# A change to a kernel

A Trainium2 kernel in raw Bass. Each change is traced through the code before it is run; then its result is given, and at the end why.

## The inputs

From the reference program:

~~~python
kernel_name = 'mk_gnn_preln_d2_gnn_r8_b230d1'
~~~

The reference program's inputs, by name, type and shape:

~~~text
x: float32 [6250, 256]
src: int32 [100000]
dst: int32 [100000]
edge_type_64: int32 [100000]
L0_gnn_w_in: float32 [256, 256]
L0_gnn_b_in: float32 [256]
L0_gnn_ln1_g: float32 [2, 256]
L0_gnn_ln1_b: float32 [2, 256]
L0_gnn_ln2_g: float32 [2, 256]
L0_gnn_ln2_b: float32 [2, 256]
L0_gnn_wq: float32 [2, 256, 256]
L0_gnn_bq: float32 [2, 256]
L0_gnn_wk: float32 [2, 256, 256]
L0_gnn_bk: float32 [2, 256]
L0_gnn_wv: float32 [2, 256, 256]
L0_gnn_bv: float32 [2, 256]
L0_gnn_wo: float32 [2, 256, 256]
L0_gnn_bo: float32 [2, 256]
L0_gnn_w1: float32 [2, 256, 1024]
L0_gnn_b1: float32 [2, 1024]
L0_gnn_w2: float32 [2, 1024, 256]
L0_gnn_b2: float32 [2, 256]
L1_gnn_query_emb: float32 [256]
L1_gnn_Wq: float32 [256, 256]
L1_gnn_bq: float32 [256]
L1_gnn_Wk: float32 [256, 256]
L1_gnn_bk: float32 [256]
L1_gnn_Wv: float32 [256, 256]
L1_gnn_bv: float32 [256]
L1_gnn_rel_w: float32 [64, 64]
L1_gnn_Wo: float32 [256, 256]
L1_gnn_bo: float32 [256]
L1_gnn_gamma: float32 [256]
L1_gnn_beta: float32 [256]
~~~

## The kernel

This version passes the check below. Parts that the changes do not touch are left out, as marked.

~~~python
from contextlib import ExitStack, nullcontext
import numpy as np
import concourse.bass as bass
from concourse import mybir
F32 = mybir.dt.float32
I32 = mybir.dt.int32
BF16 = mybir.dt.bfloat16
ALU = mybir.AluOpType
ACT = mybir.ActivationFunctionType
AX_X = mybir.AxisListType.X
P = 128
N = 6250
# ... lines 13 to 15 left out
NB = -(-N // P)
# ... lines 17 to 19 left out
HB = 16
EP = -(-E // P // HB) * HB
EPAD = EP * P
CH = 4
CPS = 6
W = CH * CPS
KMAX = NB + E // W
TYPES = 64
# ... lines 28 to 39 left out
LATER_AT = 41
# ... lines 41 to 44 left out
DEPTH = 3
# ... lines 46 to 57 left out
class Passed:
    def __init__(self, eng, semaphore, by=1):
        self.eng, self.semaphore, self.by = eng, semaphore, by
        self.count = eng.alloc_register()
        eng.reg_mov(self.count, 0)
    def wait(self):
        self.eng.reg_add(self.count, self.count, self.by)
        self.eng.wait_ge(self.semaphore, self.eng.snap(self.count, min_val=1))
def pick(eng, which, do, choices=(0, 1)):
    if isinstance(which, int):
# ... lines 68 to 79 left out
def build(nc, x, src, dst, edge_type_64, w, out):
    with ExitStack() as ctx:
        def sb(name, shape, dt=F32):
            return ctx.enter_context(nc.sbuf_tensor(name, shape, dt))
# ... lines 84 to 102 left out
        used = [0]
# ... lines 104 to 118 left out
        block_row = sb("block_row", [1, NB * 2], I32)
# ... lines 120 to 150 left out
        sm = sb("sm", [P, (W + 1) * 8])
        mrun = sb("mrun", [P, 8])
        zrun = sb("zrun", [P, 8])
        rz = sb("rz", [P, 8])
        prod = sb("prod", [P, D])
        acc = sb("acc", [P, D])
        zold = sb("zold", [P, 8])
        acc_scaled = sb("acc_scaled", [P, D])
        agg = sb("agg", [P, D])
        deg_rank = sb("deg_rank", [P, NB])[:]
        window_later = sb("window_later", [P, 2 * W], I32)
        window_at_later = sb("window_at_later", [P, 1], I32)
        round_at = sb("round_at", [P, 2])
        round_step = sb("round_step", [P, 2])
        node_at = sb("node_at", [P, RING], I32)
        valid = sb("valid", [P, W])
        index_f = sb("index_f", [P, W])
        aggT = sb("aggT", [P, KD, P])
        h1 = sb("h1", [P, D])
        xna = sb("xna", [P, D])
        xnaT = sb("xnaT", [P, KD, P])
        xnb = sb("xnb", [P, D])
        xnbT = sb("xnbT", [P, KD, P])
        bns = sb("bns", [P, 2, 6])
        mv = sb("mv", [P, 2, 2])
# ... lines 176 to 181 stand in the diff
        ps_w = pb("ps_w", [P, 512])
        ps_acc = pb("ps_acc", [P, 512])
        ps_big = pb("ps_big", [P, 2, 512])
        ps_kv = pb("ps_kv", [P, 512])[:]
        ps_q = pb("ps_q", [P, 512])
        ps_query = ps_q[:, 0:D]
        ps_types = ps_kv[0:W, 0:P // 2].bitcast(BF16)
        ps_pairs = [ps_w[:], ps_kv, ps_w[:]]
        ps_rel = [ps_big[:, 0, :], ps_big[:, 1, :], ps_kv]
        dst_i = carve(EP, I32)
        lo_i = carve(EP, I32)
        hi_i = carve(EP, I32)
        lo_b = carve(EP, BF16)
        hi_b = carve(EP, BF16)
        iota_b = carve(P, BF16)
        iota_rows = carve(P * HB, BF16).rearrange("p (n t) -> p n t", t=HB)
        oh_lo = [carve(P * HB, BF16).rearrange("p (n t) -> p n t", t=HB) for _ in range(2)]
        oh_hi = [carve(NB * HB, BF16).rearrange("p (n t) -> p n t", t=HB) for _ in range(2)]
        EW = EP + W
        edge_i = carve(2 * EW, I32)
        window_sb = [carve(HB * 2 * W, I32).rearrange("p (t w) -> p t w", w=2 * W) for _ in range(2)]
        below = carve(P)
        below_b = carve(P, BF16)
        ones_f = carve(P)
        ones_b = carve(P, BF16)
# ... lines 207 to 214 left out
        before = carve(CLASSES * NB)
# ... lines 216 to 281 left out
        def bias_load(at, row):
            return bias_rest[at // D:at // D + 1, :], row.rearrange("(a n) -> a n", a=1)
# ... lines 284 to 325 left out
        class Blocks:
            def __init__(self, eng):
                self.eng = eng
                self.chunks = eng.alloc_register()
                self.rounds = eng.alloc_register()
                eng.reg_mov(self.chunks, 0)
                eng.reg_mov(self.rounds, 0)
            def next(self, b):
                def word(c, lo, hi):
                    sl = slice(2 * b + c, 2 * b + c + 1) if isinstance(b, int) else bass.ds(2 * b + c, 1)
                    return self.eng.value_load(block_row[0:1, sl], min_val=lo, max_val=hi)
                last, earlier = word(0, 1, CPS), word(1, 0, KMAX)
                before = [self.eng.snap(reg, min_val=0, max_val=most)
                          for reg, most in ((self.chunks, KMAX * CPS), (self.rounds, KMAX))]
                self.eng.reg_add(self.chunks, self.chunks, earlier * CPS + last)
                self.eng.reg_add(self.rounds, self.rounds, earlier + 1)
                return last, before[0], earlier, before[1]
        class Later:
            def __init__(self, eng):
                self.eng = eng
                self.rounds = eng.alloc_register()
                eng.reg_mov(self.rounds, 0)
            def next(self, b):
                at = 2 * b + 1
                sl = slice(at, at + 1) if isinstance(b, int) else bass.ds(at, 1)
                earlier = self.eng.value_load(block_row[0:1, sl], min_val=0, max_val=KMAX - NB)
                before = self.eng.snap(self.rounds, min_val=0, max_val=KMAX - NB)
                self.eng.reg_add(self.rounds, self.rounds, earlier)
                return earlier, before
        def later_number(q):
            return nc.s_assert_within(q, 0, KMAX - NB - 1, skip_runtime_bounds_check_because="all rounds but the blocks' first are at most one per W edges")
        def round_number(k):
            return nc.s_assert_within(k, 0, KMAX - 1, skip_runtime_bounds_check_because="a block has a round per W edges of its fullest node at most")
        def behind(b, lag):
            return nc.s_assert_within(b - lag, 0, NB - 1 - lag, skip_runtime_bounds_check_because="runs only where b is at least the lag")
        def one(parity):
            return slice(parity, parity + 1) if isinstance(parity, int) else bass.ds(parity, 1)
        def flat(ap):
            return ap.rearrange("p a n -> p (a n)")
        def exists(b):
            return not isinstance(b, int) or 0 <= b < NB
# ... lines 367 to 373 left out
        def deviations(done):
            nc.scalar.activation(sd[:], mv[:, :, 1], ACT.Sqrt, bias=eps_col[:]).then_inc(done, 1)
# ... lines 376 to 379 left out
        def deviation(n, done):
            nc.scalar.activation(sd[:, n:n + 1], mv[:, n, 1:2], ACT.Sqrt, bias=eps_col[:]).then_inc(done, 1)
# ... lines 382 to 389 left out
        def bias(to, at):
            nc.tensor.matmul(to, ones_rows[:], bias_parts[:, at:at + to.shape[-1]], start=True, stop=False)
        def project(to, ofT, wt, at, cols=(0, D)):
            a, z = cols
            bias(to, at + a)
# ... lines 395 to 401 left out
        with nc.Block() as block:
            @block.sync
            def _(sp):
                def load_x(i):
                    rows = N - (NB - 1) * P if isinstance(i, int) and i == NB - 1 else P
                    if not isinstance(i, int) or i >= RING:
                        sp.wait_ge(p_xna, i - RING + 1)
                        settle(sp)
                    if not isinstance(i, int) or i:
                        sp.wait_ge(p_x, 16 * i)
                        settle(sp)
                    at = slice(i * P, i * P + rows) if isinstance(i, int) else bass.ds(i * P, P)
                    sp.dma_start(flat(x_in[0:rows, one(i % RING), :]), x[at, :]).then_inc(p_x, 16)
                def store_record(i):
                    sp.wait_ge(p_rec, i + 1)
                    if not isinstance(i, int) or i:
                        sp.wait_ge(p_recst, 32 * i)
                        settle(sp)
                    at = slice(i * P, (i + 1) * P) if isinstance(i, int) else bass.ds(i * P, P)
                    sp.dma_start(kv_dram[0][at, :], part(i, 0, 2)).then_inc(p_recst, 16)
                    sp.dma_start(rec_by_node[at, :], part(i, 0, 4)).then_inc(p_recst, 16)
# ... lines 423 to 432 left out
                def store_later(j):
                    earlier, before_j = later.next(j)
                    with sp.If(earlier > 0):
                        with sp.Fori(0, earlier) as r:
                            q = later_number(before_j + r)
                            sp.wait_ge(p_slot, q + 1)
                            sp.dma_start(slot_index[bass.ds(q + NB, 1)].rearrange("a p w -> p (a w)"),
                                         flat(idx[:, one(q % 2), :])).then_inc(p_slotst, 16)
                            sp.dma_start(slot_meta[bass.ds(q + NB, 1)].rearrange("a p w -> p (a w)"),
# ... lines 442 to 484 left out
                sp.dma_start(block_row[:], block_table.rearrange("(a b) c -> a (b c)", a=1)).then_inc(t_row, 16)
# ... lines 486 to 494 left out
                for t in range(LATER_AT + 5, NB + 5):
                    iteration(t)
                    if t < LATER_AT + 7:
                        at = (t - LATER_AT) * 7
                        with sp.Fori(at, at + 7) as j:
# ... lines 500 to 509 left out
            def _(pool):
                def gather_later(earlier):
                    with pool.If(earlier > 0):
                        with pool.Fori(0, earlier):
                            asked.wait()
                            settle(pool)
                            pool.indirect_dma_start(
                                window_later[:], None, windows, bass.IndirectOffsetOnAxis(ap=window_at_later[:], axis=0),
# ... lines 518 to 524 left out
                for b in range(NB):
                    pool.indirect_dma_start(node_table, bass.IndirectOffsetOnAxis(ap=rank_i[:, b:b + 1], axis=0),
# ... lines 527 to 532 left out
                for b in range(NB):
                    pool.indirect_dma_start(
                        window_i[:, b, :], None, windows, bass.IndirectOffsetOnAxis(ap=node_rank[:, b, 1:2], axis=0),
# ... lines 536 to 540 left out
                with pool.Fori(0, NB) as j:
                    earlier, _ = later.next(j)
                    gather_later(earlier)
            @block.vector
            def _(dve):
                step = Steps(dve, t_step)
                def prepare():
# ... lines 548 to 554 left out
                    nc.vector.memset(eps_col[:], EPS)
# ... lines 556 to 578 left out
                def onehots(c, u):
                    if not isinstance(c, int) or c >= 2:
                        dve.wait_ge(t_hist, c - 1)
                        settle(dve)
                    at = bass.ds(c * HB, HB) if not isinstance(c, int) else slice(c * HB, (c + 1) * HB)
                    nc.vector.tensor_tensor(oh_lo[u], iota_rows, lo_b[:, at].unsqueeze(1).broadcast_to([P, P, HB]),
                                            ALU.is_equal)
                    nc.vector.tensor_tensor(oh_hi[u], iota_rows[:, 0:NB, :],
                                            hi_b[:, at].unsqueeze(1).broadcast_to([P, NB, HB]),
# ... lines 588 to 656 left out
                def block_sizes():
# ... lines 658 to 666 left out
                    ceil_div(b0[:, 3:4], b0[:, 2:3], CPS)
                    step(nc.vector.tensor_scalar(b0[:, 4:5], b0[:, 3:4], -1.0, -float(CPS), ALU.add, ALU.mult))
# ... lines 669 to 681 left out
                def later_rounds(j):
                    earlier, before_j = later.next(j)
                    with dve.If(earlier > 0):
                        first_of_block = Steps(dve, p_roundat, dve.snap(blocks_with_later, min_val=0))
# ... lines 686 to 707 left out
                def clear_slots(i):
                    nc.vector.tensor_copy(kv[:, bass.ds(i * 8, 8), :].rearrange("p a (z d) -> p (a z) d", d=D),
                                          zeros_b[:].unsqueeze(1).broadcast_to([P, 16, D]))
                def iteration(t):
# ... lines 712 to 721 left out
                    if exists(t - 2):
                        if not isinstance(t, int) or t - 2 >= RING:
# ... lines 724 to 782 left out
            def _(act):
# ... lines 784 to 787 left out
                def windows_of(c, u):
                    if not isinstance(c, int) or c >= 2:
                        act.wait_ge(t_winst[u], 16 * ((c - u) // 2))
                        settle(act)
                    for n in range(2):
                        at = edge_i[:, bass.ds(n * EW + c * HB, 1) if not isinstance(c, int) else
                                    slice(n * EW + c * HB, n * EW + c * HB + 1)]
                        at = bass.AP(tensor=at.tensor, offset=at.offset, ap=[at.ap[0], [1, HB], [1, W]])
                        ins = nc.scalar.copy(window_sb[u][:, :, n * W:(n + 1) * W], at)
                    ins.then_inc(t_win, 1)
                def iteration(t):
# ... lines 799 to 806 left out
                    if exists(t):
                        act.wait_ge(p_vara, t + 1)
                        deviation(0, p_sda)
                    if exists(t - 2):
                        act.wait_ge(p_varb, t - 1)
                        deviation(1, p_sdb)
# ... lines 813 to 825 left out
                for n, a in enumerate((src, edge_type_64)):
                    act.dma_start(edge_i[:, n * EW:(n + 1) * EW],
                                  bass.AP(tensor=a.tensor, offset=0, ap=[[EP, P], [1, EW]])).then_inc(t_ld_edges, 16)
# ... lines 829 to 848 left out
            def _(pe):
# ... lines 850 to 871 left out
                def iteration(t, counted=lambda: None):
                    if exists(t - 4):
                        pe.wait_ge(p_tbT, t - 3)
                        if not isinstance(t, int) or t >= 5:
# ... lines 876 to 886 left out
                    if exists(t - 1):
                        pe.wait_ge(p_taT, t)
                        if not isinstance(t, int) or t >= 2:
# ... lines 890 to 923 left out
        moved_by_dma = ("idx", "meta", *(f"kv{c}" for c in range(CPS)), "rec", "recx", "recst", "scat", "wload", "nodes")
        between = {name: sem(name) for name in (
            "mul", "score", "relk", "to_exp", "exped", "scaled", "weighted", "summed", "acc", "agg", "round", "start",
            "norm", "residual", "second", "scale1", "scale2", "aggT", "aggTs", "w", "var1", "sd1", "var2", "sd2", "rs1", "xn1", "xT1", "xTs1", "f1", "g", "f2", "rs2", "xn2", "xT2", "xTs2", "qkv", "recq", "types", "typesT", "typesTs", "pairs", "away", "onehot", "relp", "relrow", "outx", "last",
# ... lines 928 to 930 left out
        for l in range(3):
            H = HEADS[l]
# ... lines 933 to 943 left out
            kv_sem = [s[f"kv{c}"] for c in range(CPS)]
# ... lines 945 to 948 left out
            def last_round(counts):
                last, chunks_before, earlier, rounds_before = counts
                return (round_number(rounds_before + earlier), chunks_before + earlier * CPS, last)
            def iterate(eng, iteration, peeled=DEPTH, whole=NB - 1 if typed else NB):
                for b in range(peeled):
                    iteration(b)
                with eng.Fori(peeled, whole) as b:
                    iteration(b)
                for b in range(whole, NB + DEPTH):
                    iteration(b)
            def last_block(b):
                return isinstance(b, int) and b == NB - 1
            def next_round(k):
                return round_number(k + 1)
            def earlier_rounds(eng, counts, do):
                _, chunks_before, earlier, rounds_before = counts
                with eng.If(earlier > 0):
                    with eng.Fori(0, earlier) as j:
                        do(round_number(rounds_before + j), chunks_before + j * CPS, CPS)
                    eng.nop()
            with nc.Block() as block:
                @block.sync
                def _(sp):
# ... lines 972 to 1013 left out
                    def store_record(b):
                        recorded.wait()
                        settle(sp)
                        with sp.If(b >= 1) if not isinstance(b, int) else nullcontext():
# ... lines 1018 to 1023 left out
                    blocks = Blocks(sp)
                    with sp.Fori(0, NB) as b:
# ... lines 1026 to 1030 left out
                        _, _, earlier, rounds_before = blocks.next(b)
# ... lines 1032 to 1045 left out
                def _(pool):
                    summed, recorded = Passed(pool, s["summed"]), Passed(pool, s["recq"])
                    scattered = Passed(pool, s["scat"], 16)
                    def scatter(b):
                        def do(u):
# ... lines 1051 to 1054 left out
                            pool.indirect_dma_start(
                                to, bass.IndirectOffsetOnAxis(ap=scatter_to[:, u:u + 1], axis=0), of, None,
# ... lines 1057 to 1059 left out
                        with pool.If(b >= 1) if not isinstance(b, int) else nullcontext():
# ... lines 1061 to 1063 left out
                    def gather_nodes(b):
                        landed = s["recx" if l else "rec"]
                        def do(u):
                            to, of = (rec_in[:, u, AT_X:REC], x) if l else (rec_in[:, u, AT_K:AT_X], rec_by_node)
                            pool.indirect_dma_start(
                                to, None, of, bass.IndirectOffsetOnAxis(ap=node_at[:, u:u + 1], axis=0),
# ... lines 1070 to 1079 left out
                    def gather_round(u, k, chunks_left):
                        def gather(c):
                            pool.wait_ge(s["used"], k * CPS + c + 1)
                            settle(pool)
                            pool.wait_ge(s["taken"], k * CPS + c + 1)
                            settle(pool)
                            for slot in range(c * CH, (c + 1) * CH):
                                pool.indirect_dma_start(
                                    kv[:, u * W + slot, :], None, kv_dram[l],
                                    bass.IndirectOffsetOnAxis(ap=idx[:, u, slot:slot + 1], axis=0)).then_inc(
                                        kv_sem[c], 16)
                        for c in range(CPS):
# ... lines 1092 to 1097 left out
                    released = Passed(pool, s["outx" if l else "var1"])
                    blocks = Blocks(pool)
                    with pool.Fori(0, NB) as b:
                        counts = blocks.next(b)
# ... lines 1102 to 1106 left out
                        last, _, earlier, rounds_before = counts
                        with pool.Fori(0, earlier + 1) as j:
                            k = round_number(rounds_before + j)
                            chunks_left = pool.snap((earlier - j) * CPS + last, min_val=1, max_val=KMAX * CPS)
# ... lines 1111 to 1119 left out
                def _(dve):
                    def chunk_of(k, c, z):
                        return chunks[:, one((k % 2) * CPS + c), :, z * D:(z + 1) * D].rearrange("p a s d -> p (a s) d")
# ... lines 1123 to 1125 left out
                    def scores(b, k, chunk0, filled, meanwhile=lambda: None):
# ... lines 1127 to 1130 left out
                        def add_relation(c):
                            at = chunk_of(k, c, 0).rearrange("p s (h d) -> p s h d", h=H)
                            nc.vector.tensor_tensor(
                                at, at, rel_of(k, c).unsqueeze(2).broadcast_to([P, CH, H, DH]),
                                ALU.add).then_inc(s["relk"], 1)
                        def products(c):
                            if typed:
                                dve.wait_ge(s["relk"], chunk0 + c + 1)
                            at = chunk_of(k, c, 0)
                            nc.vector.tensor_tensor(at, at, q, ALU.mult).then_inc(s["mul"], 1)
                        def head_sums(c):
                            dve.wait_ge(s["mul"], chunk0 + c + 1)
                            settle(dve)
                            nc.vector.tensor_reduce(
                                scw[:, slice(c * CH * H, (c + 1) * CH * H) if isinstance(c, int) else
                                    bass.ds(c * (CH * H), CH * H)].rearrange("p (s h) -> p s h", h=H),
# ... lines 1147 to 1160 left out
                        for c in range(1, CPS):
                            if isinstance(filled, int):
                                next_chunk(c)
                            else:
                                with dve.If(filled > c):
# ... lines 1166 to 1173 left out
                        if typed:
                            products(filled - 1)
                        head_sums(filled - 1)
                    def rel_of(k, c):
                        at = slice(c * CH * TYPES, (c + 1) * CH * TYPES) if isinstance(c, int) else bass.ds(
                            c * (CH * TYPES), CH * TYPES)
                        return rel_rows[:, one(k % 2), at].rearrange("p a (s d) -> p (a s) d", d=TYPES)
                    def maxima(step, b, k, chunk0, filled):
# ... lines 1182 to 1185 left out
                        dve.wait_ge(s["score"], chunk0 + filled)
# ... lines 1187 to 1200 left out
                    def add_weights(step):
                        dve.wait_ge(s["zinit"], dve.snap(several, min_val=1))
# ... lines 1203 to 1221 left out
                    def weigh(k, chunk0, filled):
                        with dve.Fori(0, filled) as c:
                            at = chunk_of(k, c, 1).rearrange("p s (h d) -> p s h d", h=H)
                            wt = exw[:, bass.ds(c * (CH * H), CH * H)].rearrange("p (s h) -> p s h", h=H)
                            nc.vector.tensor_tensor(at, at, wt.unsqueeze(3).broadcast_to([P, CH, H, DH]),
                                                    ALU.mult).then_inc(s["weighted"], 1)
                        dve.nop()
                    def start(b):
                        dve.wait_ge(s["query"], b + 1)
                        settle(dve)
                        r = rec_in[:, one(b % RING), :]
                        old = smw[:, W * H:]
                        if typed:
                            nc.vector.memset(old, -1e37).then_inc(s["start"], 1)
                        else:
                            Steps(dve, s["start"], b * 2)(
                                nc.vector.tensor_tensor(prod[:], flat(r[:, :, AT_K:AT_K + D]), ps_query, ALU.mult))
                            nc.vector.tensor_reduce(old, prod[:].rearrange("p (h d) -> p h d", h=H), AX_X,
                                                    ALU.add).then_inc(s["start"], 1)
# ... lines 1241 to 1256 left out
                    def residual_moments(b):
                        dve.wait_ge(s["residual"], 2 * b + 2)
                        settle(dve)
                        nc.vector.bn_aggr(mv[:, 0, :], bns[:, 0, :]).then_inc(s["var1"], 1)
                    def row_free(b):
                        if not isinstance(b, int) or b >= OUT_RING:
                            with nullcontext() if isinstance(b, int) else dve.If(b >= OUT_RING):
# ... lines 1264 to 1306 left out
                    def scales1(b):
                        dve.wait_ge(s["sd1"], b + 1)
# ... lines 1309 to 1312 left out
                    def scales1_and_2(b):
                        dve.wait_ge(s["sd1"], b + 1)
                        scales_of_both(Steps(dve, s["scale1"], b), s["rs1"])
                    def iteration(b):
# ... lines 1317 to 1319 left out
                        if exists(b):
                            landed(0)
                            counts = blocks.next(b)
                            k, chunk0, filled = last_round(counts)
                            start(b)
                            def whole(k, chunk0, filled):
                                extra = Steps(dve, s["round"], dve.snap(extras, min_val=0))
                                scores(b, k, chunk0, filled)
                                maxima(extra, b, k, chunk0, filled)
                                rescale(extra, k)
                                extra(nc.vector.tensor_copy(smw[:, W * H:], mrun[:, 0:H]))
                                settle(dve)
                                weigh(k, chunk0, filled)
                                dve.reg_add(extras, extras, 6)
                                landed(0)
                            earlier = counts[2]
# ... lines 1336 to 1340 left out
                            earlier_rounds(dve, counts, whole)
# ... lines 1342 to 1346 left out
                            scores(b, k, chunk0, filled, beside)
                            maxima(last, b, k, chunk0, filled)
# ... lines 1349 to 1363 left out
                        if exists(b):
                            settle(dve)
                            with dve.If(earlier > 0):
                                more = Steps(dve, s["round"], dve.snap(extras, min_val=0))
# ... lines 1368 to 1375 left out
                                dve.nop()
                        if exists(b - 1) and exists(b - 2) and not typed:
                            scales1_and_2(b - 1)
                        elif exists(b - 1):
                            scales1(b - 1)
                        elif exists(b - 2) and not typed:
                            scales2()
                        if exists(b):
                            weight_sums(b)
                            even_out(b, k)
                            weigh(k, chunk0, filled)
                    extras = dve.alloc_register(f"l{l}_extras")
                    dve.reg_mov(extras, 0)
                    several = dve.alloc_register(f"l{l}_several")
                    dve.reg_mov(several, 0)
                    landings = [Passed(dve, kv_sem[c], LANDED) for c in range(CPS)]
                    dve.sem_inc(s["taken"], CPS)
                    scattered, stored = Passed(dve, s["scat"], 16), Passed(dve, s["recst"], 16)
                    blocks = Blocks(dve)
                    iterate(dve, iteration)
                @block.scalar
                def _(act):
                    def sum_out(k):
                        act.wait_ge(s["summed"], k + 1)
                        nc.scalar.copy(acc[:], ps_acc[:, 0:D]).then_inc(s["acc"], 1)
# ... lines 1401 to 1406 stand in the diff
                            act.nop()
                    def take_sums(rounds):
                        act.wait_ge(s["summed"], rounds)
                        nc.scalar.copy(agg[:], ps_acc[:, 0:D]).then_inc(s["agg"], 1)
                    def turn_sums(b):
                        act.wait_ge(s["aggT"], b + 1)
                        nc.scalar.copy(aggT[:], ps_t).then_inc(s["aggTs"], 1)
                    def query_row(b):
                        act.wait_ge(s["rec"], by_rec * (b + 1))
                        settle(act)
                        nc.scalar.copy(ps_query, flat(rec_in[:, one(b % RING), AT_Q:AT_Q + D])).then_inc(s["query"], 1)
                    def exp_round(k, upcoming=None):
                        act.wait_ge(s["to_exp"], k + 1)
                        if upcoming is not None:
# ... lines 1421 to 1427 stand in the diff
                        act.wait_ge(s["typesT"], k + 1)
                        nc.scalar.copy(typesT, ps_types).then_inc(s["typesTs"], 1)
                        def away(g):
                            act.wait_ge(s["pairs"], k * GROUPS + g + 1)
                            nc.scalar.activation(onehotT[:, g, :], ps_pairs[g], ACT.Abs,
                                                 bias=minus_type[:]).then_inc(s["away"], 1)
                        def matched(g):
                            act.wait_ge(s["away"], k * GROUPS + g + 1)
                            nc.scalar.activation(onehotT[:, g, :], onehotT[:, g, :], ACT.Relu, scale=-1.0,
                                                 bias=1.0).then_inc(s["onehot"], 1)
                        away(0)
                        away(1)
                        matched(0)
# ... lines 1441 to 1446 stand in the diff
                                           ps_rel[g]).then_inc(s["relrow"], 1)
                    def start(b, k):
                        act.wait_ge(s["rec"], by_rec * (b + 1))
                        settle(act)
                        if not isinstance(b, int) or b:
                            act.wait_ge(s["scaled"], k)
                            settle(act)
                        if typed:
                            nc.scalar.activation(acc[:], flat(rec_in[:, one(b % RING), AT_V:AT_V + D]), ACT.Copy,
                                                 scale=no_edge[:, one(b)]).then_inc(s["acc"], 1)
                        else:
                            nc.scalar.activation(acc[:], flat(rec_in[:, one(b % RING), AT_V:AT_V + D]), ACT.Copy,
                                                 scale=has_edge[:, one(b)]).then_inc(s["acc"], 1)
                    def feed_forward(b):
                        act.wait_ge(s["xT1"], b + 1)
                        for c in range(KD):
                            ins = nc.scalar.activation(xnaT[:, c, :], ps_t[:, c, :], ACT.Identity,
                                                       scale=ln2[:, l, 0, c:c + 1], bias=ln2[:, l, 1, c:c + 1])
                        ins.then_inc(s["xTs1"], 1)
                    def hidden(b):
                        for f in range(KF):
                            act.wait_ge(s["f1"], b * 2 + f // 4 + 1)
                            nc.scalar.activation(gT[:, f, :], ps_big[:, f // 4, (f % 4) * P:(f % 4 + 1) * P], ACT.Gelu,
                                                 bias=b_1[:, l, f:f + 1]).then_inc(s["g"], 1)
                    def normed1(b):
                        act.wait_ge(s["rs1"], b + 1)
                        nc.scalar.activation(xna[:], h1[:], ACT.Identity, scale=rs[:, 0, 0:1],
                                             bias=rs[:, 0, 1:2]).then_inc(s["xn1"], 1)
                    def normed2(b):
                        to = rec_out[:, one(b % OUT_RING), :]
                        if l == 0:
                            nc.scalar.activation(xnb[:], flat(to[:, :, AT_H:AT_H + D]), ACT.Identity,
                                                 scale=rs[:, 1, 0:1], bias=rs[:, 1, 1:2]).then_inc(s["xn2"], 1)
                        else:
                            nc.scalar.activation(xnb[:], flat(to[:, :, AT_X:AT_X + D]), ACT.Relu,
                                                 scale=rs[:, 1, 0:1], bias=rs[:, 1, 1:2]).then_inc(s["xn2"], 1)
                            act.wait_ge(s["xn2"], b + 1)
                            nc.scalar.copy(flat(to[:, :, AT_H:AT_H + D]), xnb[:])
                    def turn_normed(b):
                        act.wait_ge(s["xT2"], b + 1)
                        for c in range(KD):
                            if l == 0:
                                ins = nc.scalar.activation(xnbT[:, c, :], ps_t2[:, c, :], ACT.Identity,
                                                           scale=ln1[:, 1, 0, c:c + 1], bias=ln1[:, 1, 1, c:c + 1])
                            else:
                                ins = nc.scalar.activation(xnbT[:, c, :], ps_t2[:, c, :], ACT.Identity,
                                                           bias=query[:, c:c + 1])
                        ins.then_inc(s["xTs2"], 1)
                    def record(b):
                        to = rec_out[:, one(b % OUT_RING), :]
                        act.wait_ge(s["qkv"], b + 1)
# ... lines 1498 to 1503 stand in the diff
                        if exists(b - 2) and not typed:
                            hidden(b - 2)
                        if exists(b):
                            counts = blocks.next(b)
                            k, chunk0, filled = last_round(counts)
                            start(b, counts[3])
                        if exists(b - 1):
# ... lines 1511 to 1523 stand in the diff
                            settle(act)
                            act.wait_ge(s["var1"], b)
                            deviations(s["sd1"])
                        elif exists(b - 1):
                            act.wait_ge(s["var1"], b)
                            deviation(0, s["sd1"])
                        elif exists(b - 2) and not typed:
                            act.wait_ge(s["var2"], b - 1)
                            deviation(1, s["sd2"])
                        if exists(b - 1):
                            normed1(b - 1)
                        elif exists(b - 2) and not typed:
                            act.wait_ge(s["rs2"], 1)
                            settle(act)
                        if exists(b - 2) and not typed:
                            normed2(b - 2)
                        if exists(b - 3) and not typed:
                            record(b - 3)
                        if exists(b - 1) and not typed:
                            feed_forward(b - 1)
                        if exists(b - 2) and not typed:
                            turn_normed(b - 2)
                        if exists(b):
# ... lines 1547 to 1555 stand in the diff
                        pe.wait_ge(s["scaled"], k + 1)
                        nc.tensor.matmul(ps_acc[:, 0:D], ident[:], acc_scaled[:], start=True, stop=False,
                                         skip_group_check=True)
                        with pe.Fori(0, filled) as c:
                            pe.wait_ge(s["weighted"], chunk0 + c + 1)
                            at = chunks[:, one((k % 2) * CPS + c), :, D:2 * D]
                            for slot in range(CH):
                                mm = nc.tensor.matmul(ps_acc[:, 0:D], ident[:], at[:, :, slot, :].rearrange(
                                    "p a d -> p (a d)"), start=False, stop=False, skip_group_check=True)
                            mm.then_inc(s["used"], 1)
                        nc.tensor.matmul(ps_acc[:, 0:32], ident_b[:], zeros_b[:, 0:32], start=False, stop=True,
                                         skip_group_check=True).then_inc(s["summed"], 1)
                    def relation_rows(k):
                        if not isinstance(k, int):
                            pe.wait_ge(s["relrow"], GROUPS * k)
                            settle(pe)
                        pe.wait_ge(s["types"], k + 1)
                        nc.tensor.transpose(ps_types, types[:], ident_b[:]).then_inc(s["typesT"], 1)
                        pe.wait_ge(s["typesTs"], k + 1)
                        for g in range(GROUPS):
                            if g == 2:
                                pe.wait_ge(s["away"], k * GROUPS + 1)
                            for pair in range(4):
                                at = (g * 4 + pair) * P
                                mm = nc.tensor.matmul(ps_pairs[g][:, pair * P:(pair + 1) * P], select[:, at:at + P],
                                                      typesT, start=True, stop=True)
                            mm.then_inc(s["pairs"], 1)
                        for g in range(GROUPS):
                            pe.wait_ge(s["onehot"], k * GROUPS + g + 1)
                            for pair in range(4):
                                for part in range(3):
                                    mm = nc.tensor.matmul(ps_rel[g][:, pair * P:(pair + 1) * P],
                                                          onehotT[:, g, pair * P:(pair + 1) * P], rel_part[:, part, :],
                                                          start=(part == 0), stop=(part == 2))
                            mm.then_inc(s["relp"], 1)
                    def turn_sums(b):
                        pe.wait_ge(s["agg"], b + 1)
                        transposes(ps_t, agg, s["aggT"])
# ... lines 1594 to 1611 left out
                    def feed_out(b):
                        to = ps_w[:, D:2 * D]
                        if not isinstance(b, int) or b >= 2:
# ... lines 1615 to 1624 left out
                    def next_kv(b):
                        pe.wait_ge(s["xTs2"], b + 1)
                        if not isinstance(b, int) or b:
# ... lines 1628 to 1630 left out
                    def next_q(b):
                        if not isinstance(b, int) or b + 1 < NB:
# ... lines 1633 to 1635 left out
                    def iteration(b):
                        if exists(b - 2) and not typed:
                            feed_forward(b - 2)
                        if exists(b - 1):
                            turn_sums(b - 1)
# ... lines 1641 to 1649 left out
                        if exists(b):
                            counts = blocks.next(b)
                            k, chunk0, filled = last_round(counts)
                            def whole(k, chunk0, filled):
                                if typed:
                                    relation_rows(next_round(k))
                                sums(k, chunk0, filled)
                            earlier_rounds(pe, counts, whole)
                            if typed and not last_block(b):
                                relation_rows(next_round(k))
# ... lines 1660 to 1665 left out
                        if exists(b):
                            sums(k, chunk0, filled)
                    pe.sem_inc(s["used"], 2 * CPS)
                    blocks = Blocks(pe)
                    if typed:
                        relation_rows(0)
                    iterate(pe, iteration)
# ... lines 1673 to 1701 left out
~~~

## The check

Each version is built for the chip and then run in the instruction-level simulator with its race detector on. The run must end, and the outputs must be finite and agree with the reference within bounds. A version can fail by a data race, a semaphore race, a deadlock, NaN or inf, wrong values, a read of memory that it has not written, or a refusal by the build. The simulator fills memory that was never written with NaN and refuses most reads of bytes that still belong to an earlier tile.

## Change 1, to the kernel above

~~~diff
--- before.py
+++ after.py
@@ -176,6 +176,7 @@
         sd = sb("sd", [P, 2])
         rs = sb("rs", [P, 2, 2])
         eps_col = sb("eps_col", [P, 1])
+        warm = sb("warm", [P, 1])
         ps_t = pb("ps_t", [P, 512])[:, 0:D].rearrange("p (c n) -> p c n", c=KD)
         ps_t2_w = pb("ps_t2_w", [P, 512])
         ps_t2 = ps_t2_w[:, 0:D].rearrange("p (c n) -> p c n", c=KD)
@@ -1401,6 +1402,12 @@
                     def free_unused(k, filled):
                         act.wait_ge(s["summed"], k + 1)
                         settle(act)
+                        release(filled)
+                    def free_behind(b):
+                        at = 2 * (b - 1)
+                        sl = slice(at, at + 1) if isinstance(b, int) else bass.ds(at, 1)
+                        release(act.value_load(block_row[0:1, sl], min_val=1, max_val=CPS))
+                    def release(filled):
                         with act.If(filled < CPS):
                             with act.Fori(filled, CPS):
                                 act.sem_inc(s["used"], 1)
@@ -1421,7 +1428,7 @@
                             settle(act)
                             query_row(upcoming)
                         nc.scalar.activation(exw, smw, ACT.Exp, scale=scale).then_inc(s["exped"], 1)
-                    def relation_rows(k):
+                    def match_types(k):
                         act.wait_ge(s["meta"], 16 * (k + 1))
                         settle(act)
                         nc.scalar.copy(types[:], flat(meta[:, one(k % META_RING), W:2 * W])).then_inc(s["types"], 1)
@@ -1441,6 +1448,7 @@
                         away(2)
                         matched(1)
                         matched(2)
+                    def take_relations(k):
                         for g in range(GROUPS):
                             act.wait_ge(s["relp"], k * GROUPS + g + 1)
                             nc.scalar.copy(flat(rel_rows[:, one(k % 2), g * 512:(g + 1) * 512]),
@@ -1498,6 +1506,35 @@
                         nc.scalar.copy(flat(to[:, :, 0:2 * D]), ps_kv)
                         nc.scalar.copy(scatter_to[:, one(b % OUT_RING)], flat(node_rank[:, one(b), 0:1]))
                         nc.scalar.copy(flat(to[:, :, 2 * D:3 * D]), ps_w[:, 0:D]).then_inc(s["recq"], 1)
+                    def load_exp():
+                        nc.scalar.activation(warm[:], eps_col[:], ACT.Exp)
+                    def typed_iteration(b):
+                        if exists(b - 1):
+                            take_sums(act.snap(blocks.rounds, min_val=1))
+                            turn_sums(b - 1)
+                        if exists(b):
+                            counts = blocks.next(b)
+                            k, chunk0, filled = last_round(counts)
+                            def whole(k, chunk0, filled):
+                                match_types(next_round(k))
+                                take_relations(next_round(k))
+                                exp_round(k)
+                                sum_out(k)
+                            earlier_rounds(act, counts, whole)
+                            if not last_block(b):
+                                match_types(next_round(k))
+                            exp_round(k, None if last_block(b) else b + 1)
+                        if exists(b - 1):
+                            act.wait_ge(s["var1"], b)
+                            deviation(0, s["sd1"])
+                            normed1(b - 1)
+                        if exists(b) and not last_block(b):
+                            take_relations(next_round(k))
+                            start(b + 1, act.snap(blocks.rounds, min_val=1))
+                        if exists(b - 1):
+                            free_behind(b)
+                        if exists(b):
+                            load_exp()
                     def iteration(b):
                         if exists(b - 1):
                             take_sums(act.snap(blocks.rounds, min_val=1))
@@ -1511,13 +1548,9 @@
                             turn_sums(b - 1)
                         if exists(b):
                             def whole(k, chunk0, filled):
-                                if typed:
-                                    relation_rows(next_round(k))
                                 exp_round(k)
                                 sum_out(k)
                             earlier_rounds(act, counts, whole)
-                            if typed and not last_block(b):
-                                relation_rows(next_round(k))
                             exp_round(k, None if last_block(b) else b + 1)
                         if exists(b - 1) and exists(b - 2) and not typed:
                             act.wait_ge(s["var2"], b - 1)
@@ -1547,9 +1580,13 @@
                             free_unused(k, filled)
                     blocks = Blocks(act)
                     if typed:
-                        relation_rows(0)
+                        match_types(0)
+                        take_relations(0)
                     query_row(0)
-                    iterate(act, iteration, whole=NB - 1)
+                    if typed:
+                        start(0, 0)
+                        load_exp()
+                    iterate(act, typed_iteration if typed else iteration, whole=NB - 1)
                 @block.tensor
                 def _(pe):
                     def sums(k, chunk0, filled):
~~~

### Trace

1. Hunks in order.
 - `warm`, [P,1] in SBUF, is added: 4 bytes of payload per partition.
 - `release(filled)` is split out of `free_unused`. `free_behind(b)` loads word 2(b-1) of `block_row` and releases that block's unused chunks on `used`.
 - Scalar `relation_rows` is split into `match_types` (`types`, `typesT`, `onehotT`) and `take_relations` (`ps_rel` to `rel_rows`, `relrow`).
 - `load_exp` and `typed_iteration` are new. `start(b + 1)` moves to the end of iteration b, and the release for b-1 goes behind it.
 - `iteration` loses its typed parts. The typed prologue gains `start(0, 0)` and `load_exp()`.

2. Is `load_exp` legal, and is its input written? `activation(warm, eps_col, Exp)` is a [P,1] SBUF-to-SBUF ScalarE operation. `nc.vector.memset(eps_col[:], EPS)` wrote the input in the first phase, and earlier deviations already read it. Nothing reads `warm`. Its repeated writes are on one FIFO engine with a whole iteration of waits between them. This is sound.

3. Does the relation split lose a buffer guard?
 - Prologue: match(0), then take(0). Block 0 with no earlier rounds: match(1), exp(0), take(1). Block 1: match(2), exp(1), take(2).
 - `onehotT` and `types` are rewritten only after the preceding take waited on `relp` for all groups, so PE has finished reading `onehotT`.
 - take(k+1) writes `rel_rows` slot (k+1)%2, last used by round k-1. For a block's last round it now runs after `to_exp` k+1, later than before, so DVE has finished that slot's reads.
 - On PE, the three `ps_rel` areas are distinct, and the next `relation_rows` waits `relrow >= GROUPS*k` before reusing `ps_kv`.
 - Lines 1660 to 1665 of PE are left out, so other writes to those banks after the relation matmuls cannot be judged. `sums` itself writes `ps_acc`, another bank.

4. Does the early `start(b+1)` overwrite `acc` too soon?
 - `blocks.rounds` after `blocks.next(b)` is the round total through b, say R = k+1. `start` waits `scaled >= R`, so the round-k rescale has read `acc`.
 - Block 0: R=1, scaled 1, then acc for block 1. Block 47: record 48 is awaited with `by_rec * 49`, already needed by `query_row(48)`. Block 48 (NB-1) starts nothing.
 - The order of `acc` increments (start, then one `sum_out` per earlier round) is unchanged. `one(b+1)` reaches at most 48. This closes on `act.wait_ge(s["scaled"], k)`.

5. Could the ScalarE order hang? After exp(k), it waits `var1 >= b`, gives `sd1`, and waits `rs1`. DVE reaches `scales1(b - 1)` from exactly that `sd1`. `take_relations` waits on `relp`, which PE issues before `sums(k)`. `start` waits for `scaled`, which does not need the release. No cycle is visible in the printed lines.

6. Could the delayed release starve the gathers? `used` starts at 2*CPS = 12, and round k chunk c waits for `6k+c+1`, or `6(k-2)+c+1` real releases.
 - Let block b begin with round r and let block b-1's last round r-1 have f filled chunks, f >= 1. Before `free_behind(b)`, the real count is 6(r-1)+f.
 - Round r needs at most 6(r-1): met.
 - With an earlier round, round r+1 needs up to 6r. After PE's six increments for r the count is 6r+f: met. Later earlier rounds repeat this.
 - `landed(0)` at the end of `whole` needs only 6(r-1)+1, met by f >= 1. No deadlock.

7. Are the releases complete and in range? Iteration 0 releases nothing. Iteration 1 loads word 0, iteration 3 in the loop loads word 4, iteration 48 loads word 94, iteration 49 loads word 96 and releases block 48. Iteration 50 has no b-1. Each block is released once.

8. Could a gather overwrite live bytes? Round r+1 chunk c shares space with round r-1. Any `used` increment by PE in round r follows all its matmuls of round r-1, and PE completes matmuls in order. The ScalarE release follows `take_sums`, which waited for that sum. The data are safe either way.

9. Are the two incrementers of `used` still ordered? PE performs `mm.then_inc(s["used"], 1)` per filled chunk; ScalarE performs `act.sem_inc(s["used"], 1)`.
 - Before: `free_unused(k, filled)` waited `summed >= k+1`, after PE's round-k increments. It preceded, in ScalarE program order, the next `exp_round`, without which PE could not get `weighted` for the next round. So the increments had one order.
 - Now: for block b, ScalarE issues exp(k), deviation, normed1, take_relations, start(b+1), and only then releases block b-1. PE's `sums(k)` needs `scaled` and `weighted`, which follow `exped` and `sd1`. Neither depends on the release. The release waits for summed k, not k+1.

10. Numbers, no earlier rounds, blocks 0, 1, 2 on rounds 0, 1, 2, with f(0)=2 as an example.
 - After sums(0), `used` is 14. In iteration 1 ScalarE adds four for block 0 while PE adds one per chunk of round 1.
 - Pool gathers round 2, chunk 2, with `pool.wait_ge(s["used"], 2 * 6 + 2 + 1)`, value 15. PE's round-1 chunk 0 can supply the fifteenth unit, or ScalarE's first release can.
 - Does `taken` order it? That counter is raised by DVE and awaited by Pool, and cannot order PE's increment with ScalarE's. Does `start(b+1)`? Its `scaled` wait orders DVE before ScalarE, while the same `scaled` frees PE, so both run together.
 - The same overlap recurs in a middle trip: block 20's PE increments against the release of block 19 whenever it has fewer than six chunks filled. Block 48's PE increments overlap the release of block 47 too, although no later gather remains there.

11. Does every block have six filled chunks, which would empty the release loop? `word(0, 1, CPS)` admits 1 to 6, and the `If(filled < CPS)` exists for partial last rounds. The data tables are not printed, but blocks holding differing degrees make partial rounds expected.

12. Weighing. Buffers, ranges, counts and progress close. The remaining fault is step 10: removing the `summed >= k+1` wait and placing the release after exp(k) leaves a Pool wait on `used` that either a PE or a ScalarE increment can meet. It needs only a partly filled block and does not corrupt data, so the race detector would be what stops the run. Some doubt remains on whether the check flags increments that are harmless to the data. The forecast is a semaphore race.

Verdict before the run: it fails with a semaphore race (chance of passing: 36 in 100).

### Result

The version failed with a semaphore race.

~~~text
SemaphoreRace: PE (I-19668) increments semaphore 206:used from 18 to 19 and is not ordered after Pool (I-14012)'s wait for it >= 15, which can be met by Activation (I-18313) (incremented it to 15) and also by this update: on hardware the wait may pass after either.
~~~

## Trying a fix

Steps 9 and 10 found it: Activation's late release meets Pool's `used` wait for 15, while PE's update from 18 to 19 is ordered after neither. The repair must put each release after its block's `summed` and before the next `exp_round`, as the old order did.

~~~diff
--- before.py
+++ after.py
@@ -1404,5 +1404,7 @@
                         settle(act)
                         release(filled)
-                    def free_behind(b):
+                    def free_behind(b, rounds):
+                        act.wait_ge(s["summed"], rounds)
+                        settle(act)
                         at = 2 * (b - 1)
                         sl = slice(at, at + 1) if isinstance(b, int) else bass.ds(at, 1)
@@ -1511,5 +1513,7 @@
                     def typed_iteration(b):
                         if exists(b - 1):
-                            take_sums(act.snap(blocks.rounds, min_val=1))
+                            rounds = act.snap(blocks.rounds, min_val=1)
+                            take_sums(rounds)
+                            free_behind(b, rounds)
                             turn_sums(b - 1)
                         if exists(b):
@@ -1532,6 +1536,4 @@
                             take_relations(next_round(k))
                             start(b + 1, act.snap(blocks.rounds, min_val=1))
-                        if exists(b - 1):
-                            free_behind(b)
                         if exists(b):
                             load_exp()
~~~

The release now follows all PE increments of the finished block through `summed`, and every later PE increment needs an `exp_round` issued after it, so `used` has one order, earlier rounds included. The totals are unchanged and the releases only come earlier, so no gather starves. The repeated `summed` wait asks for a count already awaited. The remaining risk is a second fault in the relation split or the early `start`, hidden by the first stop. Chance of passing: 83 in 100.

The patched version passed the check.

The run confirms that the early release passes the check; it was not run on a chip. The patch cures the fault for the check and gives up the place of a block's release behind the next `exp_round`. "The repair must put" is too strong: a wait on PE could also order the two engines. Neither the repeated `summed` wait nor its `settle(act)` is proven to be needed.

## Why change 1 failed

The rule comes from the message and the settled meaning of a wait for at least a count: where both engines add 1 per chunk, as here, an increment it did not count has to be ordered after the wait, or after the increments it counted. Before the change, `free_unused` stood ahead of the next `exp_round`, which PE's next increments follow through `exped` and `weighted`; its `summed` wait gave the other half. No harm to the result on a chip follows: the count never exceeds finished releases.

On a chip. Only the checker objects to this; by the code and the pages no harm to the result on a chip follows (not run).

The trace in hindsight. The forecast was right. Steps 9 and 10 decided it, and the example of two filled chunks in step 10 agrees with the message. Step 12 counts the removed `summed >= k+1` wait as part of the fault, but `take_sums` in the failing version still waited for the sum of the block being released; the place after exp(k) is what matters. The result settles the doubt in step 12: the checker does flag an increment that harms no data. It also shows that block 0 has unfilled chunks, which step 11 only expected. Step 3 left PE's unseen lines open, and the patched version shows no fault there.

To carry over. When a release on a semaphore with two incrementing engines is moved, check, for each wait on that semaphore, that an increment by either engine which the wait did not count is ordered after the wait or after the increments that it counted. Here the place of the release before the next `exp_round` gives that order; correct counts and safe buffers do not.
